# A change to a kernel

A Trainium2 kernel in Tile. Each change is traced through the code before it is run; then its result is given, and at the end why.

## The inputs

From the reference program:

~~~python
kernel_name = 'mk_conv_preact_d4_conv_nhwc64_595e38'
~~~

The reference program's inputs, by name, type and shape:

~~~text
x: float32 [4, 256, 64, 64]
L0_conv_w1a: float32 [256, 256]
L0_conv_b1a: float32 [256]
L0_conv_w2a: float32 [256, 256]
L0_conv_b2a: float32 [256]
L0_conv_w1b: float32 [256, 256]
L0_conv_b1b: float32 [256]
L0_conv_w2b: float32 [256, 256]
L0_conv_b2b: float32 [256]
L0_conv_qkv_w: float32 [768, 256]
L0_conv_qkv_b: float32 [768]
L0_conv_wo_w: float32 [256, 256]
L0_conv_wo_b: float32 [256]
L0_conv_lepe_w: float32 [256, 1, 3, 3]
L0_conv_lepe_b: float32 [256]
L1_conv_w1a: float32 [256, 256]
L1_conv_b1a: float32 [256]
L1_conv_w2a: float32 [256, 256]
L1_conv_b2a: float32 [256]
L1_conv_w1b: float32 [256, 256]
L1_conv_b1b: float32 [256]
L1_conv_w2b: float32 [256, 256]
L1_conv_b2b: float32 [256]
L1_conv_qkv_w: float32 [768, 256]
L1_conv_qkv_b: float32 [768]
L1_conv_wo_w: float32 [256, 256]
L1_conv_wo_b: float32 [256]
L1_conv_lepe_w: float32 [256, 1, 3, 3]
L1_conv_lepe_b: float32 [256]
L2_conv_pe: float32 [4096, 256]
L2_conv_order: int32 [4096]
L2_conv_norm_w: float32 [256]
L2_conv_norm_b: float32 [256]
L2_conv_in_proj_w: float32 [1024, 256]
L2_conv_conv_w: float32 [512, 4]
L2_conv_conv_b: float32 [512]
L2_conv_x_proj_w: float32 [48, 512]
L2_conv_dt_proj_w: float32 [512, 16]
L2_conv_dt_proj_b: float32 [512]
L2_conv_A_log: float32 [512, 16]
L2_conv_D: float32 [512]
L2_conv_out_proj_w: float32 [256, 512]
L3_conv_ln_g: float32 [256]
L3_conv_ln_b: float32 [256]
L3_conv_ln1_g: float32 [64]
L3_conv_ln1_b: float32 [64]
L3_conv_in_proj_w: float32 [64, 256]
L3_conv_conv_w: float32 [128, 4]
L3_conv_conv_b: float32 [128]
L3_conv_x_proj_w: float32 [128, 36]
L3_conv_dt_proj_w: float32 [4, 128]
L3_conv_dt_proj_b: float32 [128]
L3_conv_A_log: float32 [128, 16]
L3_conv_Dparam: float32 [128]
L3_conv_out_proj_w: float32 [128, 64]
L3_conv_skip_scale: float32 [1]
L3_conv_fc1_w: float32 [64, 256]
L3_conv_fc1_b: float32 [256]
L3_conv_fc2_w: float32 [256, 64]
L3_conv_fc2_b: float32 [64]
L3_conv_outc_w: float32 [256, 256]
L3_conv_bn_g: float32 [256]
L3_conv_bn_b: float32 [256]
L3_conv_bn_m: float32 [256]
L3_conv_bn_v: float32 [256]
~~~

## The kernel

This version passes the check below. Parts that the changes do not touch are left out, as marked.

~~~python
from contextlib import ExitStack
import concourse.bass as bass
import concourse.tile as tile
from concourse import mybir
from concourse.masks import make_identity
from concourse._compat import with_exitstack
F32 = mybir.dt.float32
BF16 = mybir.dt.bfloat16
U32 = mybir.dt.uint32
AF = mybir.ActivationFunctionType
ALU = mybir.AluOpType
AX = mybir.AxisListType
ET = mybir.EngineType
PSUM = bass.MemoryType.PSUM
# ... lines 15 to 23 left out
DS = 16
NT = 512
NC = 1024
# ... lines 27 to 35 left out
class Net:
    def __init__(self, tc, ctx):
# ... lines 38 to 55 left out
        pick = const.tile([P, DS], F32, name="pick_f")
        nc.vector.tensor_tensor(pick, self.ident[:, 0:DS], self.ident[:, 32 : 32 + DS], ALU.add)
        self.pick = const.tile([P, DS], BF16, name="pick")
        nc.vector.tensor_tensor(self.pick, pick, self.ident[:, 64 : 64 + DS], ALU.add)
# ... lines 60 to 62 left out
    def attention_layers(self, x, w_drams, v_drams):
        tc, nc = self.tc, self.nc
        with ExitStack() as ctx:
            big = ctx.enter_context(tc.tile_pool(name="at_b", bufs=1, reuse_waits="tile"))
            wp = ctx.enter_context(tc.tile_pool(name="at_w", bufs=1, reuse_waits="tile"))
            norm = ctx.enter_context(tc.tile_pool(name="at_n", bufs=2, reuse_waits="tile"))
# ... lines 69 to 97 left out
            def gn(lay, s, psum, eng=nc.gpsimd):
# ... lines 99 to 103 left out
                    box[tag] = psum().tile([P, NT], F32, tag="mm", name=f"gn_{tag}")
# ... lines 105 to 115 left out
                def center():
                    mean = self.small.tile([P, 8], F32, tag="gn_mean", name="gn_mean")
                    nc.vector.tensor_copy(mean, box["pm"][:, 0:8])
                    lay["xn"][s] = xn = norm.tile([P, 2, 8, S], F32, tag="xn", name="att_xn")
                    eng.tensor_tensor(xn, xs, wide(mean), ALU.subtract)
# ... lines 121 to 138 left out
                return (
                    sums, lambda: columns("pm", box["s1"]), center, square, reduce,
# ... lines 141 to 151 left out
                    box[tag] = psum().tile([P, NT], F32, tag="mm", name=f"gn_{tag}")
# ... lines 153 to 205 left out
            def lepe(lay, s, psum=None, pool=False):
                vec, box, steps = lay["vec"], {}, []
                def tap(m, kh, kw):
# ... lines 209 to 211 left out
                    w, first = vec[:, i : i + 1], kh == 0 and kw == 0
# ... lines 213 to 219 left out
                    def step():
                        out = acc = lep
                        if psum:
                            if first:
                                box[m] = psum.tile([P, NT], F32, tag="lp", name="lp", bufs=1)
                            acc = box[m].rearrange("p (w h) -> p w h", h=S)
                            if kh < 2 or kw < 2:
                                out = acc
                        if first:
                            bias = vec[:, LEPE_B + m : LEPE_B + m + 1]
                            eng.tensor_scalar(out, win, w, bias, ALU.mult, ALU.add)
                        else:
                            eng.scalar_tensor_tensor(out, win, w, acc, ALU.mult, ALU.add)
                    return (weigh, add) if pool and not first else (step,)
                for m in range(2):
                    for kh in range(3):
                        for kw in range(3):
                            steps.extend(tap(m, kh, kw))
                return steps
# ... lines 239 to 387 left out
                        ps = psum.tile([P, NT], F32, tag="mm", name="win_ps")
# ... lines 389 to 400 left out
                ps = psum.tile([P, NT], F32, tag="mm", name="logit_ps")
# ... lines 402 to 413 left out
            def window_phase(lay, work, psum, idx, nxt, taps):
# ... lines 415 to 430 left out
                def indices(i):
                    if 1 < i < n_pair:
                        loads, win = nc.values_load_multi_w_load_instructions(
                            row[0:1, 2 * i : 2 * i + 2, :], engines=[ET.SP], min_val=0,
                            max_val=NW * NW - 1,
                            skip_runtime_bounds_check_because="places among 64 columns",
                        )
                        regs[i] = [win[0:TOPK], win[TOPK:]]
                    elif i < n_pair:
                        regs[i] = []
                        for w in range(2):
                            p = window(i, w)
                            loads, win = nc.values_load_multi_w_load_instructions(
                                idx[p : p + 1, 0:TOPK], engines=[queue(i, w)[1]], min_val=0,
                                max_val=NW * NW - 1,
                                skip_runtime_bounds_check_because="places among 64 columns",
                            )
                            regs[i].append(win)
                def gather(i):
                    if i < n_pair:
                        for w, win in enumerate(regs.pop(i)):
# ... lines 452 to 529 left out
                def values(i):
                    ov[i] = psum.tile([P, 2, 8, 2, 8], F32, tag="ov", name="ov_ps", bufs=1)
                    for w in range(2):
                        t = kv.pop((i, w))
                        for m in range(2):
                            for j in range(2):
                                for h in range(2):
                                    for b in range(2):
                                        p0 = b * 64 + h * 32
                                        c0 = C + m * P + p0
                                        nc.tensor.matmul(
                                            ov[i][p0 : p0 + 32, m, :, w, :],
# ... lines 542 to 574 left out
                begins, mids, ends, left = {}, {}, {}, []
                def plan(steps, *where):
                    for f, (at, i) in zip(steps, where):
                        if i < n_pair:
                            at.setdefault(i, []).append(f)
                        else:
                            left.append(f)
                for s in range(2 if nxt else NW - 1):
                    i = 4 * s + 7
                    plan(stats(s, lambda: psum, nxt), (ends, i), (ends, i + 1), (begins, i + 2),
                         (mids, i + 2), (ends, i + 2), (mids, i + 3), (ends, i + 3),
                         (ends, i + 4), (begins, i + 5), (ends, i + 6), (ends, i + 7))
                for i in range(n_pair):
# ... lines 588 to 590 left out
                    if i:
# ... lines 592 to 595 left out
                        for t in begins.get(i, ()):
# ... lines 597 to 599 left out
                    for t in mids.get(i, ()):
# ... lines 601 to 639 left out
                    for t in ends.get(i, ()):
# ... lines 641 to 647 left out
                def tail(m):
                    def step():
                        if m == 0:
                            own_rows(n_pair - 1)
                        project(NW - 1, m, box["psum"])()
                    return step
# ... lines 654 to 656 left out
            with tc.tile_pool(name="at_p0", bufs=2, space=PSUM, reuse_waits="tile") as psum:
                box = {"psum": psum}
                g = [gn_four(layers[0], s, lambda: box["psum"]) for s in range(2)]
                for step in (g[0][0], g[1][0], g[0][1], g[0][2], g[0][3], g[1][1], g[1][2]):
                    step()
            tail = g[1][3:]
            for i, lay in enumerate(layers):
                with tc.tile_pool(name=f"at_a{i}", bufs=1, reuse_waits="tile") as work, tc.tile_pool(
# ... lines 665 to 679 left out
                with tc.tile_pool(name=f"at_c{i}", bufs=1, reuse_waits="tile") as work, tc.tile_pool(
# ... lines 681 to 691 left out
    def col_stats(self, x, psum):
# ... lines 693 to 696 left out
        def columns(ps, src, first, last):
            nc.tensor.matmul(ps, self.one_ln, src, start=first, stop=last)
# ... lines 699 to 739 left out
                box["pm2"] = psum.tile([P, NT], F32, tag="mm", name="cs_pm2")
            for c in range(2):
                t0 = c * T + n_early + s * NT
                columns(box["pm2"], x[:, t0 : t0 + NT], s + c == 0, s + c == 2)
        def late_squares(s, sq):
            if s == 0:
                box["pv2"] = psum.tile([P, NT], F32, tag="mm", name="cs_pv2")
            for c in range(2):
                columns(box["pv2"], sq[:, c, s * NT : (s + 1) * NT], s + c == 0, s + c == 2)
        def finish():
            total("t1", box["pm2"])
            m, d, v = box["s1"], box["t1"], box["s2"]
            nc.vector.tensor_tensor(m, m, d, ALU.add)
            nc.vector.tensor_scalar(m, m, 1.0 / (2 * S), box["a"], ALU.mult, ALU.add)
            nc.vector.tensor_tensor(m, m, m, ALU.mult)
            nc.vector.scalar_tensor_tensor(v, v, 1.0 / (2 * S), m, ALU.mult, ALU.subtract)
            total("t2", box["pv2"])
            nc.vector.scalar_tensor_tensor(
                v, box["t2"], 1.0 / (2 * S), v, ALU.mult, ALU.add
            )
            return v
# ... lines 761 to 767 stand in the diff
        pb, da, cb, h, hc = {}, {}, {}, {}, {}
        n_slot, n_f32 = len(slots), 2
        def is_apart(i):
            return 0 < i < n_slot and slots[i][1] in apart
        def pieces(i):
            return halves if i == n_slot - 1 else [slice(0, NC)]
        def load_c(i):
            if i < len(slots):
                blk, n = slots[i]
                cb[i] = loop.tile([P, NC], F32, tag="cb", name="cb", bufs=4)
                nc.sync.dma_start(cb[i], blk["cd"][1, n].partition_broadcast(P))
        def load_b(i):
            if is_apart(i):
                blk, n = slots[i]
                pb[i] = loop.tile([P, NC], F32, tag="bb", name="bb", bufs=1)
                nc.sync.dma_start(pb[i], blk["cd"][0, n].partition_broadcast(P))
        def product(i):
            if is_apart(i):
                nc.gpsimd.tensor_tensor(pb[i], slots[i][0]["du"], pb[i], ALU.mult)
        def spread(i):
            if i < len(slots) and not is_apart(i):
                blk, n = slots[i]
                pb[i] = psb.tile([P, NC], F32, tag="pb", name="pb")
                for ss in halves:
# ... lines 792 to 802 left out
        def decay(i, in_psum=False):
            if i < len(slots) and is_apart(i) == in_psum:
                blk, n = slots[i]
                if in_psum:
                    da[i] = psb.tile([P, NC], F32, tag="pb", name="dap")
                else:
                    da[i] = loop.tile([P, NC], F32, tag="da", name="da", bufs=4)
                nc.scalar.activation(da[i], blk["delta"], AF.Exp, scale=blk["a"](n))
        def keep(i):
            if i >= 0 and not slots[i][0]["last"]:
                blk, n = slots[i]
                nc.scalar.activation(blk["state"](n), h[i][:, NC - 1 : NC], AF.Copy)
        def turn(i):
            if i >= 0:
                blk, n = slots[i]
                if n == 0:
                    blk["y"] = psy.tile([P, NC], F32, tag="y", name="y")
                t = hc.pop(i)
                for j in range(NC // P):
                    ss = slice(j * P, j * P + P)
                    nc.tensor.matmul(
                        blk["y"][:, ss], t[:, ss], self.ident, is_transpose=True,
# ... lines 825 to 839 stand in the diff
                        t = slice(ss.start + i * P, ss.start + i * P + P)
                        nc.tensor.matmul(
                            ps[:, i * P : (i + 1) * P], blk["du"][:, t], self.ident,
                            is_transpose=True, start=(i == 0), stop=False,
                        )
                    nc.tensor.matmul(ps, blk["diag_d"], blk["u"][:, ss], start=False, stop=True)
        for i in range(3):
            load_c(i)
        for i in range(4):
            load_b(i)
        for i in range(2):
            spread(i)
        for i in range(3):
            decay(i)
            for f in first[i]:
                f()
        for i in range(2):
            decay(i, True)
            product(i)
# ... lines 859 to 864 stand in the diff
                if ss.start:
                    state = h[i][:, ss.start - 1 : ss.start]
                nc.vector.tensor_tensor_scan(
                    h[i][:, ss], da[i][:, ss], pb[i][:, ss], state, ALU.mult, ALU.add
                )
            product(i + 2)
            hc[i] = loop.tile([P, NC], F32, tag="hc", name="hc", bufs=3)
            for ss in pieces(i):
                nc.gpsimd.tensor_tensor(hc[i][:, ss], h[i][:, ss], cb[i][:, ss], ALU.mult)
            decay(i + 3)
            keep(i - 1)
            load_c(i + 3)
            load_b(i + 4)
            if i >= DS and n != ends[0]:
                end(slots[i - DS][0], n)
            for step in blk["bg"].get(n, ()):
                step()
            if i >= DS and n == ends[0]:
                end(slots[i - DS][0], n)
            spread(i + 2)
            for step in blk["bg"].get(n + 0.5, ()):
                step()
            turn(i - 1)
            decay(i + 2, True)
# ... lines 889 to 895 stand in the diff
    def exp_ln_tables(self):
        self.nc.scalar.preload_act_table_set("natural_log_exp_and_others")
    def rsqrt(self, out, v, bias):
        self.nc.scalar.activation(out, v, AF.Ln, bias=bias)
        self.nc.scalar.activation(out, out, AF.Exp, scale=-0.5)
    def eps_row(self, row, var):
        self.nc.vector.tensor_scalar(
            row, var.rearrange("p (g o) -> p g o", o=1).to_broadcast([P, 32, 2]),
            1e-5, 2e-5, ALU.add, ALU.mult,
        )
        return row.rearrange("p (o g) t -> p o (g t)", o=1).to_broadcast([P, NT // S, S])
    def norm_steps(self, src, dst, erow, gain, shift, psum, keep=None, eng=None):
        nc = self.nc
        eng = eng or nc.gpsimd
        box = {}
        def mean():
            box["pm"] = pm = psum.tile([P, NT], F32, tag="mm", name="ln_pm")
            for c in range(2):
                nc.tensor.matmul(pm, self.one_ln, src()[:, c, :], start=(c == 0), stop=(c == 1))
        def center():
            nc.vector.tensor_tensor(
                dst, src(),
                box["pm"].rearrange("p (o t) -> p o t", o=1).to_broadcast([P, 2, NT]),
                ALU.subtract,
            )
            box["sq"] = sq = keep() if keep else src()
            nc.scalar.activation(sq, dst, AF.Square)
        def deviation():
            pv = psum.tile([P, NT], F32, tag="mm", name="ln_pv")
# ... lines 925 to 940 left out
        return mean, center, deviation, scale, affine
# ... lines 942 to 946 left out
    def scan_consts(self, wp, al, d):
        nc = self.nc
        nb = d.shape[1]
        a_neg = al.rearrange("p (b n) -> p b n", n=DS)
# ... lines 951 to 956 left out
    def delta_steps(self, blk, wdt, work, psum):
        nc = self.nc
        box = {}
        def proj(s):
            if s == 0:
                blk["delta"] = work.tile([P, NC], F32, tag="delta", name="delta")
            ss = slice(s * NT, s * NT + NT)
            box[s] = ps = psum.tile([P, NT], F32, tag="mm", name="dt_ps")
            nc.tensor.matmul(ps, wdt[64:P], blk["bct"][64:P, ss], start=True, stop=True)
            e = blk["delta"][:, ss]
# ... lines 967 to 969 left out
        def add(s):
            e = blk["delta"][:, s * NT : s * NT + NT]
            nc.vector.scalar_tensor_tensor(e, box[s], 0.0, e, ALU.max, ALU.add)
        def times_u(eng=nc.gpsimd):
            blk["du"] = work.tile([P, NC], F32, tag="du", name="du")
            eng.tensor_tensor(blk["du"], blk["delta"], blk["u"], ALU.mult)
        return lambda: proj(0), lambda: add(0), lambda: proj(1), lambda: add(1), times_u
    def table_steps(self, blk, make, project, psum, n_part):
        nc = self.nc
        def proj(s, part):
# ... lines 980 to 991 left out
            if s == 1:
                for i, r in enumerate((64, 96)):
                    nc.sync.dma_start(blk["cd"][i], blk["bct"][r : r + DS, :])
# ... lines 995 to 1009 left out
            ps = psum.tile([P, NT], F32, tag="mm", name="cw_ps")
# ... lines 1011 to 1017 left out
    def mamba_layer(self, x, bridge, pe_dram, w_in, w_cw, w_x, w_dt, w_out, v_dram):
        tc, nc = self.tc, self.nc
        ND = 4
        with ExitStack() as ctx:
            wp = ctx.enter_context(tc.tile_pool(name="m2_w", bufs=1, reuse_waits="tile"))
            work = ctx.enter_context(tc.tile_pool(name="m2_a", bufs=2, reuse_waits="tile"))
            loop = ctx.enter_context(tc.tile_pool(name="m2_b", bufs=2, reuse_waits="tile"))
            dram = ctx.enter_context(tc.tile_pool(name="m2_d", bufs=2, space=DRAM))
            psum = ctx.enter_context(tc.tile_pool(name="m2_p", bufs=2, space=PSUM))
            psb = ctx.enter_context(tc.tile_pool(name="m2_q", bufs=2, space=PSUM))
            psy = ctx.enter_context(tc.tile_pool(name="m2_y", bufs=1, space=PSUM))
# ... lines 1029 to 1038 left out
            win = work.tile([P, 2, NT], F32, tag="zs", name="m2_win", bufs=4)
# ... lines 1040 to 1046 left out
            state = wp.tile([P, ND, DS], F32, name="m2_state")
# ... lines 1048 to 1058 left out
            chunks = [dict(u=[None] * ND, blocks=[]) for _ in range(n_chunk)]
            for k in range(n_chunk):
                for d in range(ND):
                    chunks[k]["blocks"].append(dict(
                        a=lambda n, d=d: a_neg[:, d, n : n + 1],
                        state=lambda n, d=d: state[:, d, n : n + 1],
                        first=(k == 0), last=(k == n_chunk - 1), bg={},
# ... lines 1066 to 1087 left out
            def in_u(k, d, s, i):
                def step():
                    chunk = chunks[k]
                    if s == 0 and i == 0:
                        chunk["u"][d] = work.tile([P, NC], F32, tag="u", name="m2_u", bufs=5)
                        chunk["blocks"][d]["u"] = chunk["u"][d]
                    if i == 0:
                        chunk["ps"] = psum.tile([P, NT], F32, tag="mm", name="u_ps")
                    c = i // 2
                    for j in range(i % 2 * 2, i % 2 * 2 + 2):
                        nc.tensor.matmul(
                            chunk["ps"], wxi(c, j)[:, d * P : (d + 1) * P],
                            chunk["xn"][:, c, s * NT + j : s * NT + j + NT],
                            start=(c == 0 and j == 0), stop=(c == 1 and j == 3),
                        )
                    if i == 3:
                        nc.scalar.activation(
                            chunk["u"][d][:, s * NT : s * NT + NT], chunk["ps"], AF.Identity,
                            bias=vec[:, M2_CB + d : M2_CB + d + 1],
                        )
                return step
# ... lines 1109 to 1112 left out
            def in_z(k, d, s):
                def step():
                    blk = chunks[k]["blocks"][d]
                    if s == 0:
                        blk["zs"] = work.tile([P, NC], F32, tag="zs", name="m2_zs", bufs=4)
                    ps = psum.tile([P, NT], F32, tag="mm", name="z_ps")
                    for c in range(2):
                        nc.tensor.matmul(
                            ps, wz[:, c, d * P : (d + 1) * P],
                            chunks[k]["xn"][:, c, 3 + s * NT : 3 + s * NT + NT],
                            start=(c == 0), stop=(c == 1),
                        )
                    nc.scalar.activation(blk["zs"][:, s * NT : s * NT + NT], ps, AF.Copy)
                return step
            def silu(*what):
                def step():
                    for k, d, key in what:
                        t = chunks[k]["blocks"][d][key]
                        nc.scalar.activation(t, t, AF.Silu)
                    self.exp_ln_tables()
                return step
            def x_proj(k):
                def make():
                    bct = work.tile([P, NC], F32, tag="bct", name="m2_bct", bufs=1)
                    parts = work.tile([P, NC], BF16, tag="parts", name="m2_parts")
                    cd = dram.tile([2, DS, NC], F32, tag="cd", name="m2_cd")
                    for blk in chunks[k]["blocks"]:
# ... lines 1140 to 1146 left out
                return self.table_steps(chunks[k]["blocks"][0], make, project, psum, 2)
            def delta(k, d):
                return self.delta_steps(
                    chunks[k]["blocks"][d], wdt[:, d * P : (d + 1) * P], work, psum
                )
            def out_proj(k, s, m, parts=((0, 1), (2, 3)), in_sum=True):
# ... lines 1153 to 1155 left out
                def proj(ds):
# ... lines 1157 to 1160 left out
                    for d in ds:
                        nc.tensor.matmul(
                            box["ps"], wout[:, d, m * P : (m + 1) * P],
                            chunks[k]["blocks"][d]["zs"][:, s * NT : s * NT + NT],
# ... lines 1165 to 1173 left out
            halves = [norm(0, 0, eng=nc.vector), norm(0, 1, "zs", 4)]
            for fs in zip(*halves):
                for f in fs:
                    f()
            a_neg, diag_d = self.scan_consts(
                wp, vec[:, M2_AL : M2_AL + ND * DS], vec[:, M2_D : M2_D + ND]
            )
            for k in range(n_chunk):
                for d in range(ND):
                    chunks[k]["blocks"][d]["diag_d"] = diag_d[:, d]
            chunk = chunks[0]
            for d in range(ND):
                taps = [vec[:, M2_CW + 4 * d + j : M2_CW + 4 * d + j + 1] for j in range(4)]
                pre = loop.tile([P, NC], F32, tag="h", name="m2_pre", bufs=3)
                u = work.tile([P, NC], F32, tag="u", name="m2_u", bufs=5)
                chunk["u"][d] = chunk["blocks"][d]["u"] = u
                for s in range(0, NC, NT):
                    ps = psum.tile([P, NT], F32, tag="mm", name="pre_ps")
# ... lines 1192 to 1203 left out
                        u[:, 3 - j :], pre[:, 0 : NC - 3 + j], taps[j], u[:, 3 - j :],
                        ALU.mult, ALU.add,
                    )
                if d:
                    nc.scalar.activation(chunk["u"][d - 1], chunk["u"][d - 1], AF.Silu)
            nc.scalar.activation(chunk["u"][ND - 1], chunk["u"][ND - 1], AF.Silu)
            self.exp_ln_tables()
            cwt = work.tile([P, NT], F32, tag="zs", name="m2_cw", bufs=4)
            nc.sync.dma_start(cwt[0:4], w_cw)
            folds = self.fold_taps(wxi, win, cwt, psum)
            nc.sync.dma_start(wz, w_in.rearrange("(k p) n -> p k n", p=P)[:, :, ND * P :])
            nc.sync.dma_start(wout, w_out.rearrange("(k p) n -> p k n", p=P))
            xs0, ds = x_proj(0), delta(0, 0)
            for f in (
                xs0[0], xs0[2], xs0[1], xs0[3], ds[0], ds[1], ds[2], ds[3],
                lambda: ds[4](nc.vector),
            ):
                f()
            stats, late_stats = self.col_stats(x, psum)
            for k in range(n_chunk):
                more = k + 1 < n_chunk
                bg = [blk["bg"] for blk in chunks[k]["blocks"]]
# ... lines 1226 to 1244 stand in the diff
                if more:
                    put(3, (0, 1), z3)
                else:
                    put(2, (10, 11), z3)
                if more:
                    if k == 0:
                        put(0, (0,), (lambda: begin(1),))
# ... lines 1252 to 1260 stand in the diff
                        h0 = self.later(lambda k=k: norm(k + 2, 0), 8)
                        put(3, (4, 6, 7, 14, 15), h0[:5])
                        chunks[k + 1]["late"] = ((0, 1, 2), h0[5:])
                    if k:
                        put(0, *chunks[k]["late"])
                    u = all_u(k + 1)
                    put(1, range(5, 16), u[:11])
                    put(2, range(14), u[11:25])
                    put(3, (1, 2, 3, 4, 5, 5, 6), u[25:])
                    xs = x_proj(k + 1)
                    put(2, (13,), (silu((k + 1, 0, "u"), (k + 1, 1, "u"), (k + 1, 2, "u"),
# ... lines 1272 to 1278 stand in the diff
                    sums, about, square, squares, early_squares = stats
                    def square_into(i):
                        tag, bufs = ("pe", 1) if i % 2 else ("u", 5)
                        square(i, work.tile([P, NC], F32, tag=tag, name="cs_sq", bufs=bufs))
                    for i in range(6):
                        put(1 + (13 + i) // DS, ((13 + i) % DS,), (lambda i=i: sums(i),))
                        put(2 + (12 + i) // DS, ((12 + i) % DS,), (lambda i=i: square_into(i),))
                        put(2 + (13 + i) // DS, ((13 + i) % DS,), (lambda i=i: squares(i),))
                    put(2, (3,), (about,))
                    put(3, (3,), (early_squares,))
                    for i in range(4):
                        at = (6 + 2 * i, 7 + 2 * i)
                        put(3, at, out_proj(k, i // 2, i % 2, ((0, 1, 2),)))
            xn = bridge.tile([P, 2, NC + 3], F32, tag="w0", name="m3_xn")
            rs = bridge.tile([P, NC], F32, tag="w1", name="m3_rs")
            first = slice(0, NT), slice(NT, NC)
            xs3 = x.rearrange("p (c t) -> p c t", c=2)
            box3 = {}
            def mean3(s):
                if s == 0:
                    nc.gpsimd.memset(xn[:, :, 0:3], 0.0)
                    box3["pm"] = psb.tile([P, NC], F32, tag="pb", name="ln_pm")
                for c in range(2):
                    nc.tensor.matmul(
                        box3["pm"][:, first[s]], self.one_ln, xs3[:, c, first[s]],
                        start=(c == 0), stop=(c == 1),
                    )
            def center(s):
                ss = first[s]
                nc.vector.tensor_tensor(
                    xn[:, :, 3 + ss.start : 3 + ss.stop], xs3[:, :, ss],
                    box3["pm"][:, ss].rearrange("p (o t) -> p o t", o=1).to_broadcast([P, 2, NT]),
                    ALU.subtract,
# ... lines 1312 to 1320 stand in the diff
            def square3(ss):
                nc.scalar.activation(
                    sq3[:, :, ss], xn[:, :, 3 + ss.start : 3 + ss.stop], AF.Square
                )
            sq = work.tile([P, 2, NC + 3], F32, tag="xn", name="cs_sq")
            pv = psb.tile([P, NC], F32, tag="pb", name="ln_pv")
            for s in range(2):
                if s == 0:
                    square3(first[0])
                for m in range(2):
                    for f in out_proj(n_chunk - 1, s, m, ((ND - 1,),), False):
                        f()
                late_square(s, sq)
            square3(first[1])
            for f in (late_sums, lambda s: late_squares(s, sq)):
                for s in range(2):
                    f(s)
            for s in range(2):
                for c in range(2):
                    nc.tensor.matmul(
                        pv[:, first[s]], self.one_ln, sq3[:, c, first[s]], start=(c == 0),
                        stop=False,
# ... lines 1343 to 1345 left out
            for ss in first:
                nc.tensor.matmul(pv[:, ss], self.one_ln, erow, start=False, stop=True)
            for ss in first:
                self.rsqrt(rs[:, ss], pv[:, ss], 0.0)
            return xn, rs, wi, erow
    def later(self, make, n):
        box = []
        def step(i):
            def run():
                if not box:
                    box.extend(make())
                box[i]()
            return run
        return [step(i) for i in range(n)]
    def grouped_mamba_layer(self, x, bridge, begun, ws_dram, outc_dram, v_dram, out_b, load):
        tc, nc = self.tc, self.nc
        w_in, w_cw, w_x, w_dt, w_out, w_f1, w_f2 = ws_dram
        with ExitStack() as ctx:
            wp = ctx.enter_context(tc.tile_pool(name="m3_w", bufs=1, reuse_waits="tile"))
            work = ctx.enter_context(tc.tile_pool(name="m3_a", bufs=2, reuse_waits="tile"))
            loop = ctx.enter_context(tc.tile_pool(name="m3_b", bufs=2, reuse_waits="tile"))
            dram = ctx.enter_context(tc.tile_pool(name="m3_d", bufs=2, space=DRAM))
            psum = ctx.enter_context(tc.tile_pool(name="m3_p", bufs=2, space=PSUM))
            psb = ctx.enter_context(tc.tile_pool(name="m3_q", bufs=2, space=PSUM))
            psy = ctx.enter_context(tc.tile_pool(name="m3_y", bufs=1, space=PSUM))
# ... lines 1371 to 1396 left out
            chunks = [dict(blocks=[]) for _ in range(n_chunk)]
            for k in range(n_chunk):
                for q in range(4):
                    chunks[k]["blocks"].append(dict(
                        a=lambda n: a_neg[:, 0, n : n + 1],
                        state=lambda n, q=q: state[:, q, n : n + 1],
                        first=(k == 0), last=(k == n_chunk - 1), bg={},
                    ))
            state = wp.tile([P, 4, DS], F32, name="m3_state")
# ... lines 1406 to 1422 left out
                return [psum.tile([P, NT], F32, tag="mm", name=name) for g in range(2)]
            def in_u(k, c, s, i):
                def step():
                    pair = chunks[k]["blocks"][2 * c : 2 * c + 2]
                    if s == 0 and i == 0:
                        for blk in pair:
                            blk["u"] = work.tile([P, NC], F32, tag="u", name="m3_u", bufs=3)
                    if i == 0:
                        chunks[k]["ups"] = two("u_ps")
                    for j in (2 * i, 2 * i + 1):
                        for g, r in enumerate((lower, upper)):
                            nc.tensor.matmul(
                                chunks[k]["ups"][g], wxi[r, j, :],
                                chunks[k]["xn"][r, c, s * NT + j : s * NT + j + NT],
                                start=(j == 0), stop=(j == 3),
                            )
                    if i == 1:
                        for g, blk in enumerate(pair):
                            nc.scalar.activation(
                                blk["u"][:, s * NT : s * NT + NT], chunks[k]["ups"][g],
                                AF.Identity, bias=vec[:, M3_CB : M3_CB + 1],
                            )
                return step
            def in_z(k, c, s):
                def step():
                    pair = chunks[k]["blocks"][2 * c : 2 * c + 2]
                    if s == 0:
                        for blk in pair:
                            blk["zs"] = work.tile([P, NC], F32, tag="zs", name="m3_zs", bufs=4)
                    ps = two("z_ps")
                    for g, r in enumerate((lower, upper)):
                        nc.tensor.matmul(
                            ps[g], wz[r], chunks[k]["xn"][r, c, 3 + s * NT : 3 + s * NT + NT],
                            start=True, stop=True,
                        )
                    for g, blk in enumerate(pair):
                        nc.scalar.activation(blk["zs"][:, s * NT : s * NT + NT], ps[g], AF.Copy)
                return step
            def silu_of(blk, key):
                nc.scalar.activation(blk[key], blk[key], AF.Silu)
            def silu(k, c, key, also=()):
                def step():
                    for blk in chunks[k]["blocks"][2 * c : 2 * c + 2]:
                        silu_of(blk, key)
                    for f in also:
                        f()
                    self.exp_ln_tables()
                return step
            def x_proj(k, q):
                blk = chunks[k]["blocks"][q]
                def make():
                    blk["bct"] = work.tile([P, NC], F32, tag="bct", name="m3_bct", bufs=1)
                    blk["parts"] = work.tile([P, NC], BF16, tag="parts", name="m3_parts")
                    blk["cd"] = dram.tile([2, DS, NC], F32, tag="cd", name="m3_cd")
# ... lines 1477 to 1479 left out
            def delta(k, q):
                return self.delta_steps(chunks[k]["blocks"][q], wdt, work, psum)
            def mlp(k, c, s):
                ss = slice(s * NT, s * NT + NT)
                box = {}
                def out_proj():
                    ps = psum.tile([P, NT], F32, tag="mm", name="m_ps")
                    for g, r in enumerate((lower, upper)):
                        nc.tensor.matmul(
                            ps[r], wout, chunks[k]["blocks"][2 * c + g]["zs"][:, ss],
# ... lines 1490 to 1495 left out
                    pv = psum.tile([P, NT], F32, tag="mm", name="m_pv")
# ... lines 1497 to 1501 left out
                def hidden(f):
                    box["ps"] = two("f1_ps")
                    for g, r in enumerate((lower, upper)):
# ... lines 1505 to 1521 left out
                def fc2(f):
# ... lines 1523 to 1530 left out
                    for g, r in enumerate((lower, upper)):
# ... lines 1532 to 1544 left out
            def out_conv(k, s, m, func=AF.Identity):
                def step():
                    ps = psum.tile([P, NT], F32, tag="mm", name="oc_ps")
                    for c in range(2):
                        nc.tensor.matmul(
                            ps, woc[:, c, m * P : (m + 1) * P],
                            chunks[k]["xo", c][:, s : s + NT], start=(c == 0), stop=(c == 1),
                        )
                    if s == 0 and m == 0:
                        chunks[k]["yo"] = work.tile([P, 4, NT], F32, tag="hid", name="yo", bufs=1)
                    nc.scalar.activation(
                        yo(k, s, m), ps, func, bias=bnb[:, m : m + 1], scale=bns[:, m : m + 1]
                    )
                return step
# ... lines 1559 to 1564 left out
            def out(k, s, m, eng=nc.gpsimd):
                def step():
                    t0 = k * NC + s
                    xs = x[:, m * T + t0 : m * T + t0 + NT]
                    eng.tensor_tensor(yo(k, s, m), xs, yo(k, s, m), ALU.add)
                    nc.sync.dma_start(out_b[m * P : (m + 1) * P, t0 : t0 + NT], yo(k, s, m))
                return step
# ... lines 1572 to 1574 left out
            first = slice(0, NT), slice(NT, NC)
# ... lines 1576 to 1585 left out
            def product(ss):
                first_ps.append(psb.tile([P, 2, NT], F32, tag="pb", name="pre_ps"))
                for g, r in enumerate((lower, upper)):
# ... lines 1589 to 1594 left out
            def evict(g, s):
                blk = chunks[0]["blocks"][g]
                if s == 0:
                    pre[g] = loop.tile([P, NC], F32, tag="h", name="m3_pre", bufs=3)
                    blk["u"] = work.tile([P, NC], F32, tag="u", name="m3_u", bufs=3)
                u, bias = blk["u"][:, first[s]], vec[:, M3_CB : M3_CB + 1]
                nc.scalar.activation(pre[g][:, first[s]], first_ps[s][:, g], AF.Copy)
                if g:
                    nc.vector.tensor_scalar(
                        u, pre[g][:, first[s]], taps[3], bias, ALU.mult, ALU.add
# ... lines 1605 to 1609 left out
            def convolve(g, s):
                u = chunks[0]["blocks"][g]["u"]
                for j in range(3):
                    d = 3 - j
                    lo, hi = max(d, first[s].start), first[s].stop
# ... lines 1615 to 1618 left out
            for ss in first:
# ... lines 1620 to 1622 left out
            a_neg, diag_d = self.scan_consts(
                wp, vec[:, M3_AL : M3_AL + DS], vec[:, M3_D : M3_D + 1]
# ... lines 1625 to 1633 left out
            for c in chunks:
                for blk in c["blocks"]:
# ... lines 1636 to 1640 left out
            for s in range(2):
                t = chunks[0]["blocks"][0]["u"][:, first[s]]
                nc.scalar.activation(t, t, AF.Silu)
            self.exp_ln_tables()
            xs0, ds0 = x_proj(0, 0), delta(0, 0)
            for f in xs0[:2]:
                f()
            for s in range(2):
                evict(1, s)
                convolve(1, s)
            for f in (*ds0[:4], lambda: ds0[4](nc.vector)):
                f()
            f1b = wp.tile([P, 2], F32, name="m3_f1b")
            pf = psum.tile([P, NT], F32, tag="mm", name="pf")
            for f in range(2):
                nc.tensor.matmul(
                    pf[:, f : f + 1], wf1[0:64, f * P : (f + 1) * P],
                    vec[0:64, M3_L1B : M3_L1B + 1], start=True, stop=True,
                )
            nc.vector.tensor_tensor(f1b, pf[:, 0:2], vec[:, M3_F1B : M3_F1B + 2], ALU.add)
            nc.vector.tensor_scalar(wf1, wf1, vec[:, M3_L1G : M3_L1G + 1], None, ALU.mult)
            nc.vector.tensor_tensor(bns, bns, vec[:, M3_BG : M3_BG + 2], ALU.mult)
            bnb = wp.tile([P, 2], F32, name="m3_bnb")
            nc.vector.tensor_tensor(bnb, bns, vec[:, M3_BM : M3_BM + 2], ALU.mult)
            nc.vector.tensor_tensor(bnb, vec[:, M3_BB : M3_BB + 2], bnb, ALU.subtract)
            pairs = [(k, c) for k in range(n_chunk) for c in range(2)]
            late = []
            for i, (k, c) in enumerate(pairs):
                even, odd = chunks[k]["blocks"][2 * c : 2 * c + 2]
# ... lines 1670 to 1675 stand in the diff
                more = c == 1 and k + 1 < n_chunk
# ... lines 1677 to 1683 stand in the diff
                if i:
                    m0, m1 = mlp(*pairs[i - 1], 0), mlp(*pairs[i - 1], 1)
                    put(even, (5, 6, 7, 10, 11, 11.5, 12, 13), m0)
                    put(even, (6, 7, 8), m1)
                    if c == 0:
                        put(even, (14, 15, 15.5), m1[3:])
                        put(odd, (0, 1), m1[6:])
                    elif i + 1 < len(pairs):
                        put(odd, (15,), m1[3:])
# ... lines 1693 to 1699 stand in the diff
                    put(even, (1, 2), [lambda ss=ss: scale(1, ss, nc.gpsimd) for ss in first])
                    put(even, (3, 3), [lambda ss=ss: affine(1, ss) for ss in first])
                    also = [lambda blk=odd: silu_of(blk, "u")]
                if i == 0:
                    put(even, (12, 13, 14, 15), folds)
                put(even, (3 if i else 5,), (silu(k, c, "zs", also),))
                if c == 1 and k:
                    put(even, (4, 5, 6, 7), [out(k - 1, *sm) for sm in outs])
                    put(even, (8,), [lambda k=k: load(slice((k - 1) * NC, k * NC))])
                if c == 0 and k:
                    put(odd, (9, 12, 15), [out_conv(k - 1, *sm) for sm in outs[:3]])
                    late.append(((0,), [out_conv(k - 1, *outs[3])]))
                if i + 1 < len(pairs):
                    nk, ncol = pairs[i + 1]
# ... lines 1714 to 1724 stand in the diff
            for s in range(2):
                ps = psum.tile([P, NT], F32, tag="mm", name="m_ps")
                for blk, r in zip(pair, (lower, upper)):
                    nc.tensor.matmul(ps[r], wout, blk["zs"][:, first[s]], start=True, stop=True)
                nc.scalar.activation(sq[s][:, 0, :], ps, AF.Square)
                nc.scalar.activation(sq[s][:, 1, :], ps, AF.Copy)
            for s in range(2):
                pv = psum.tile([P, NT], F32, tag="mm", name="m_pv")
                nc.tensor.matmul(pv, self.one_half, sq[s][:, 0, :], start=True, stop=True)
                self.rsqrt(sq[s][:, 0, :], pv, self.eps)
                nc.vector.tensor_tensor(sq[s][:, 1, :], sq[s][:, 1, :], sq[s][:, 0, :], ALU.mult)
            hid = {}
            for s in range(2):
                for f in range(2):
                    ps = psb.tile([P, 2, NT], F32, tag="pb", name="f1_ps")
                    for g, r in enumerate((lower, upper)):
                        nc.tensor.matmul(
                            ps[:, g], wf1[r, f * P : (f + 1) * P], sq[s][r, 1, :],
                            start=True, stop=True,
                        )
                    hid[s, f] = work.tile(
                        [P, 2, NT], F32, tag="du" if s else "delta", name="hid_t"
# ... lines 1747 to 1749 left out
            for s in range(2):
                ps = psum.tile([P, NT], F32, tag="mm", name="f2_ps")
# ... lines 1752 to 1755 left out
                for f in range(2):
                    for g, r in enumerate((lower, upper)):
# ... lines 1758 to 1761 left out
                nc.scalar.activation(
                    xo[:, first[s]], ps, AF.Identity, bias=vec[:, M3_F2B : M3_F2B + 1]
# ... lines 1764 to 1770 left out
def net_kernel(ctx, tc, a, out):
# ... lines 1772 to 1783 left out
    for b in range(NB):
# ... lines 1785 to 1787 left out
        with tc.tile_pool(name="bridge", bufs=1, reuse_waits="tile") as bridge:
# ... lines 1789 to 1796 left out
def _layout(inputs):
# ... lines 1798 to 1817 left out
    def x_columns(w, r):
        dt, b, c = w[:, :r], w[:, r : r + DS], w[:, r + DS :]
        zero = np.zeros((len(w), P), np.float32)
        b0 = np.concatenate([b, zero[:, :DS]], axis=1)
        return np.concatenate([b0, b0, b0, c, dt, zero[:, r:DS]], axis=1)
# ... lines 1823 to 1827 left out
    a["m2_x"] = x_columns(g["x_proj_w"].T, DS)
# ... lines 1829 to 1864 left out
~~~

## The check

Each version is built for the chip and then run in the instruction-level simulator with its race detector on. The run must end, and the outputs must be finite and agree with the reference within bounds. A version can fail by a data race, a semaphore race, a deadlock, NaN or inf, wrong values, a read of memory that it has not written, or a refusal by the build. The simulator fills memory that was never written with NaN and refuses most reads of bytes that still belong to an earlier tile. Tile gives a tile its slot at its first write; tiles of one tag take their slots in the order in which the code first writes them, while other ready work may be reordered; a deadlock over slots is found when the kernel is built.

## Change 1, to the kernel above

~~~diff
--- before.py
+++ after.py
@@ -761,7 +761,7 @@
         return (sums, about, square, squares, early_squares), (
             late_square, late_sums, late_squares, finish
         )
-    def scan_blocks(self, blocks, loop, psum, psb, psy, apart, ends, first, last={}):
+    def scan_blocks(self, blocks, loop, psum, psb, psy, apart, ends, gates, first, last={}):
         nc = self.nc
         slots = [(blk, n) for blk in blocks for n in range(DS)]
         halves = [slice(s, s + NT) for s in range(0, NC, NT)]
@@ -825,15 +825,17 @@
                         start=(n == 0 and ss.start % NT == 0),
                         stop=(n == DS - 1 and ss.stop % NT == 0),
                     )
+        def gate(blk, n):
+            for j, (ss, at) in enumerate(zip(halves, gates)):
+                if n == at:
+                    nc.vector.tensor_tensor(
+                        blk["zs"][:, ss], blk["out", j], blk["zs"][:, ss], ALU.mult
+                    )
         def end(blk, n):
             if n == ends[0]:
                 for ss in halves:
                     nc.scalar.activation(blk["du"][:, ss], blk["y"][:, ss], AF.Copy)
             for j, (ss, first) in enumerate(zip(halves, ends[1:])):
-                if n == first + 1:
-                    nc.vector.tensor_tensor(
-                        blk["zs"][:, ss], blk["out", j], blk["zs"][:, ss], ALU.mult
-                    )
                 if n == first:
                     blk["out", j] = ps = psum.tile([P, NT], F32, tag="mm", name="fin_ps")
                     for i in range(NT // P):
@@ -859,6 +861,10 @@
         for i, (blk, n) in enumerate(slots):
             if not is_apart(i):
                 nc.vector.tensor_tensor(pb[i], blk["du"], pb[i], ALU.mult)
+            for step in blk["bg"].get(("between", n), ()):
+                step()
+            if i >= DS:
+                gate(slots[i - DS][0], n)
             h[i] = loop.tile([P, NC], F32, tag="h", name="h", bufs=3)
             for ss in pieces(i):
                 state = 0.0 if blk["first"] else blk["state"](n)
@@ -889,7 +895,8 @@
             for d in (pb, da, cb):
                 del d[i]
         turn(n_slot - 1)
-        for n in range(ends[2] + 2):
+        for n in range(max(gates) + 1):
+            gate(blocks[-1], n)
             end(blocks[-1], n)
             for f in last.get(n, ()):
                 f()
@@ -1226,19 +1233,22 @@
                 def put(d, where, steps):
                     for i, f in zip(where, steps):
                         bg[d].setdefault(i, []).append(f)
+                def soft(d, places, steps):
+                    p0, a0, p1, a1, du = places
+                    put(d, (p0, ("between", a0), p1, ("between", a1), du), steps)
                 if k == 0:
                     put(0, (2, 3, 4, 5), folds)
                 if k:
                     for i, where in enumerate(((3, 4, 5), (6, 7, 8), (9, 10, 11), (12, 13, 14))):
                         put(0, where, out_proj(k - 1, i // 2, i % 2))
-                put(0, (9, 10, 11, 12, 12), delta(k, 1))
+                soft(0, (9, 11, 11, 13, 13), delta(k, 1))
                 put(0, (14, 15), (in_z(k, 0, 0), in_z(k, 0, 1)))
                 put(1, (1.5,), (silu((k, 0, "zs")),))
-                put(1, (6, 7, 8, 9, 10), delta(k, 2))
+                soft(1, (6, 8, 8, 11, 11), delta(k, 2))
                 put(1, (11, 12), (in_z(k, 1, 0), in_z(k, 1, 1)))
                 put(1, (14,), (silu((k, 1, "zs")),))
-                at = (6, 7, 8, 9, 10) if more else (5, 6, 7, 8, 9)
-                put(2, at, delta(k, 3))
+                at = (6, 8, 8, 10, 10) if more else (5, 7, 7, 9, 9)
+                soft(2, at, delta(k, 3))
                 at = (10, 11) if more else (8, 9)
                 put(2, at, (in_z(k, 2, 0), in_z(k, 2, 1)))
                 z3 = in_z(k, 3, 0), in_z(k, 3, 1)
@@ -1252,9 +1262,9 @@
                         put(0, (0, 0, 1, 3, 4, 5, 6, 7), self.later(lambda: norm(1, 0), 8))
                     h1 = self.later(lambda k=k: norm(k + 1, 1), 8)
                     if k:
-                        put(0, (2, 4, 5, 7, 8, 13, 14, 15), h1)
+                        put(0, (2, 4, 5, 7, ("between", 9), 13, 14, 15), h1)
                     else:
-                        put(0, (7, 8, 9, 12, 13, 14, 15), h1[:7])
+                        put(0, (7, 8, 9, 12, ("between", 14), 14, 15), h1[:7])
                         put(1, (1,), h1[7:])
                     if k + 2 < n_chunk:
                         put(3, (3,), (lambda k=k: begin(k + 2),))
@@ -1272,7 +1282,7 @@
                                         (k, 2, "zs")),))
                     put(3, (7,), (silu((k + 1, 3, "u"), (k, 3, "zs")),))
                     put(3, (7, 8, 8, 9), xs)
-                    put(3, (10, 11, 11, 12, 12), delta(k + 1, 0))
+                    soft(3, (10, 12, 11, 13, 13), delta(k + 1, 0))
                     put(3, (10, 11, 12, 13), xs[4:])
                 else:
                     put(2, (13,), (silu((k, 2, "zs"), (k, 3, "zs")),))
@@ -1312,9 +1322,9 @@
                 )
             self.scan_blocks(
                 [blk for c in chunks for blk in c["blocks"]], loop, psum, psb, psy, (0, 5, 10),
-                (1, 2, 4), (xs0[4:6], (), xs0[6:]),
+                (1, 2, 4), (4, 6), (xs0[4:6], (), xs0[6:]),
                 {1: [lambda: mean3(0)], 2: [lambda: center(0)], 4: [lambda: mean3(1)],
-                 5: [lambda: center(1)]},
+                 6: [lambda: center(1)]},
             )
             late_square, late_sums, late_squares, finish = late_stats
             sq3 = work.tile([P, 2, NC + 3], F32, tag="xn", name="ln_sq")
@@ -1670,6 +1680,9 @@
                 def put(blk, where, steps):
                     for i, f in zip(where, steps):
                         blk["bg"].setdefault(i, []).append(f)
+                def soft(blk, places, steps):
+                    p0, a0, p1, a1, du = places
+                    put(blk, (p0, ("between", a0), p1, ("between", a1), du), steps)
                 for where, steps in late:
                     put(even, where, steps)
                 late = []
@@ -1677,7 +1690,7 @@
                 if more:
                     h0, h1 = (self.later(lambda k=k, s=s: norm(k + 1, s), 5) for s in range(2))
                     put(even, (0,), (lambda k=k: begin(k + 1),))
-                    put(even, (0, 1, 4, 5, 6), h0)
+                    put(even, (0, ("between", 2), 4, 5, 6), h0)
                     put(even, (14, 15), h1)
                     put(odd, (1, 2, 3), h1[2:])
                 put(even, (4, 5, 9, 11, 12, 13) if i else (6, 7, 9, 11, 12, 13), x_proj(k, 2 * c + 1))
@@ -1693,7 +1706,7 @@
                         late.append(((0, 0.5, 1, 1), m1[4:]))
                     else:
                         put(odd, (3, 4, 4.5, 5, 6), m1[3:])
-                put(even, (7, 9, 8, 9, 10) if i else (9, 10, 10, 11, 11), delta(k, 2 * c + 1))
+                soft(even, (7, 9, 8, 10, 10) if i else (9, 11, 10, 12, 12), delta(k, 2 * c + 1))
                 also = [lambda k=k: out_silu(k - 1)] if c == 1 and k else []
                 if i == 0:
                     put(even, (1, 2), [in_z(0, 0, s) for s in range(2)])
@@ -1714,11 +1727,11 @@
                     put(odd, (4, 5, 6, 7), all_u(nk, ncol))
                     put(odd, (7,), (silu(nk, ncol, "u"),))
                     put(odd, (8, 8, 8, 9, 10, 11), x_proj(nk, 2 * ncol))
-                    put(odd, (9, 11, 10, 11, 12), delta(nk, 2 * ncol))
+                    soft(odd, (9, 11, 10, 12, 12), delta(nk, 2 * ncol))
                     put(odd, (13, 14), [in_z(nk, ncol, s) for s in range(2)])
             self.scan_blocks(
                 [blk for c in chunks for blk in c["blocks"]], loop, psum, psb, psy, (0, 4, 8),
-                (1, 2, 2), (xs0[2:4], (), xs0[4:]),
+                (1, 2, 2), (5, 6), (xs0[2:4], (), xs0[4:]),
             )
             k, pair = n_chunk - 1, chunks[-1]["blocks"][2:]
             sq = [work.tile([P, 2, NT], F32, tag="sq", name="m_sq") for s in range(2)]
~~~

### Trace

1. The diff in order:
 - The `scan_blocks` signature gains `gates`.
 - A new `gate` takes the `zs *= out` multiply out of `end`. It touches the `mm` PSUM tiles `fin_ps` and the `zs` tiles.
 - The slot loop runs `("between", n)` steps and `gate` after the `pb` product and before the scan.
 - The tail loop becomes `range(max(gates) + 1)`.
 - In the m2 layer, `soft` re-places the `delta` steps, one `h1` step moves to a between key, and the call adds `(4, 6)` and moves `center(1)` from 5 to 6.
 - In the m3 layer, `soft` is used likewise, one `h0` step moves to between 2, and the call adds `(5, 6)`.

2. Are the call arguments aligned? The signature is `apart, ends, gates, first, last`. m2 passes `(0, 5, 10), (1, 2, 4), (4, 6), (xs0[4:6], (), xs0[6:]), {...}`; m3 passes `(0, 4, 8), (1, 2, 2), (5, 6), (...)`. Both printed calls match.

3. Does `gate` read `blk["out", j]` before it exists? `end` sets it at `n == first`. In m2, j=0 is set at n=2 and gated at n=4; j=1 is set at n=4 and gated at n=6. In m3 both are set at n=2 and gated at 5 and 6. In the loop, `slots[i - DS][0]` with the same n names the preceding block in both calls. In the tail, m2 and m3 both run n=0..6, so the gates at 4, 5 and 6 are all reached. `center(1)` at key 6 is reached too, after `mean3(1)` at 4. The operands are fp32, one in PSUM and one in SBUF; the Trainium skill's PSUM page allows VectorE one PSUM tensor input.

4. Does any consumer read `zs` before its multiply? m2 chunk k≥1, block 0: `out_proj(k-1, 0, 0)` sits at (3, 4, 5), and blocks (2, 3) are read by its second step at 4. The gate for half 0 runs at the head of iteration 4 and `bg[4]` runs later, so the multiply precedes the read. Half 1 is first read at 9 or 10, after the gate at 6. Last chunk: `out_proj` over blocks 0, 1, 2 in block 3 begins at 6 for half 0 and at 10 for half 1; block 2 is gated at 4 and 6. m3: `m0` begins at 5 and `m1` at 6, both in integer `bg`, after the gates at the head of 5 and 6. The final MLP follows the whole tail.

5. Is `zs` already passed through Silu before the gate? In m2, block 0's Silu is at block 1, 1.5; blocks 1 and 2 have it at 14 and 13 of their own block; block 3 has it at 7, or at block 2's 13 in the last chunk. m3 has it at even 3 or 5 for both blocks of the pair. All precede the following block's gates.

6. Is `delta` complete before `decay` reads it? The latest second add is `("between", 13)`. In iteration 13, `decay(i + 3)` would name the next block's n=0, but 0 is in `apart`, so that call does nothing. n=0 is read by `decay(i + 2, True)` at the end of 14 and n=1 by `decay(i + 3)` in 14. `du` at `bg[13]` precedes `product(i + 2)` in 14. In m3 the latest places are 12 and 12. The order within each `soft` also holds: (10, 12, 11, 13, 13) projects at 10 and 11, adds at the heads of 12 and 13, then forms `du`. Nothing is read early.

7. Moved norm steps: m2 `h1[4]` is at between 9 for k≥1, after `h1[3]` at 7 and before `h1[5]` at 13. For k=0 it is at between 14, after 12 and ahead of `bg[14]`, which holds `h1[5]`. m3 `h0[1]` is at between 2, after 0 and before 4. The sequence is preserved; the bodies of m2's `norm` are left out.

8. Slots of `mm` in m2, bufs=2. Block 1 of a chunk with `more`: `fin1` lives 4 to the head of 6, a u group 5–8, p0 from 6 to the head of 8, p1 from 8 to the head of 11, the next u group 9–12, `in_z` 11 and 12. Never more than two are open. Block 2: u group 1–4, `fin0` 2 to the head of 4, `fin1` 4 to the head of 6, u group 5–8, p0 6–8, p1 8–10, u group 9–12, `in_z` 10 and 11: two again. Block 3: a u group ends at 3, `fin0` 2–4, the next u group 4–6, `fin1` 4–6; then p0 10–12 and p1 11–13 fill both. Block 0 for k≥1: `fin0` 2–4, `out_proj` 3–5, `fin1` 4–6, then 6–8, and so on. The code order alone suffices where the printed tiles show it.

9. Slots in m3: both `fin_ps` are written at n=2 and now held to 5 and 6. Does a third `mm` tile come earlier? Yes: the odd block's `put(odd, (4, 5, 6, 7), all_u(nk, ncol))` opens `two("u_ps")` at 4; even `x_proj` writes at 4; and in the last odd block `m1[3:]` starts at 3, its bodies partly left out. So `u_ps` group 1 needs `fin1`'s release, that is, the gate of iteration 6.

10. Is that a cycle? In strict code order it would be: `spread(6)` is in iteration 4 after `bg[4]`, and VectorE's `pb[6]` product, needing it, stands ahead of the gate in iteration 6. But only `mm` first writes must keep their order. `spread(6)` writes tag `pb`, so it is ready work that can pass the held `u_ps` matmul; equally, the gate reads only `fin_ps` (written at 2, before any blocked tile) and a finished `zs`, so it can pass the `pb` product. By data, `gate` depends on no later `mm` tile: `fin_ps` is built from `du`, `u`, `diag_d` and the identity, and `zs` was finished in an earlier half. No true cycle exists; the cost is a delay in `u_ps`. In the even block, `deviation` and `x_proj` at 4 wait similarly on gates with no dependence on them.

11. Buffer lifetimes of `du`, `u`, `delta`: `du` forms at most two slots later than before, while the previous block's `du` and `u` are last read by `end` at 4 (m2) or 2 (m3). m3's `u` tiles (bufs=3) are opened at odd 4 and 6, after the even block's last read at 2. These reuses stay ordered behind their readers.

12. Weighing: every moved read follows its writer, and no access is left outside Tile's own dependencies. The riskiest new access is m3's `gate` at 5 and 6 holding both `mm` slots past `u_ps` at 4. It is closed by `blk["zs"][:, ss], blk["out", j], blk["zs"][:, ss], ALU.mult`, whose inputs wait on nothing behind the held tiles. The remaining risk is a deadlock at build should the scheduler fail to move ready work past them. The forecast is a pass.

Verdict before the run: it passes the check (chance of passing: 77 in 100).

### Result

The version deadlocked.

~~~text
DeadlockException: Deadlock detected!
Tile u_ps_19702 (needed by I-19704, InstMatmult from kernel.py::1444) is waiting for a slot of tag 'mm' of pool 'm3_p' (bufs=2); all of that tag's slots are held by fin_ps_19651, u_ps_19701.
Tile cb_19780 (needed by I-19781, InstDMACopy from kernel.py::778) is waiting for a slot of tag 'cb' (without tag= or offset=, a tile's tag is its name) of pool 'm3_b' (bufs=4); all of that tag's slots are held by cb_19675, cb_19695, cb_19725, cb_19754.
If the tiles on a line above must be live at the same time, raise bufs= for their tag or give some of them another tag.
  line 1874, in kernel: with _tile.TileContext(nc) as tc:
~~~

## Trying a fix

Steps 9 and 10 found this cycle; step 10 wrongly trusted reordering. `fin_ps_19651` awaits gate 6, behind product 6 and its `spread(6)`, which follows the `u_ps_19702` matmul; cb_19780 is downstream. Both gates must precede `bg[3]`, since the last odd block's `m1[3:]` likely takes slots there.

~~~diff
--- before.py
+++ after.py
@@ -1732,5 +1732,5 @@
             self.scan_blocks(
                 [blk for c in chunks for blk in c["blocks"]], loop, psum, psb, psy, (0, 4, 8),
-                (1, 2, 2), (5, 6), (xs0[2:4], (), xs0[4:]),
+                (1, 2, 2), (3, 3), (xs0[2:4], (), xs0[4:]),
             )
             k, pair = n_chunk - 1, chunks[-1]["blocks"][2:]
~~~

Both `fin_ps` tiles are written at 2 and now multiplied at the head of 3, ahead of every `bg[3]` and `bg[4]` step; product 3 needs only `spread(3)` from iteration 1. The tail's `range(4)` reaches both gates, and Silu on `zs` is earlier. The remaining risk is a later `mm` wait: the longer-held `dt_ps` tiles could meet a left-out step near 9 to 12. Their printed neighbours leave room, so a pass is likely. Chance of passing: 85 in 100.

The patched version passed the check.

The pass confirms that releasing both `fin_ps` tiles in iteration 3 cures the fault; the patched version was not run on a chip. It gives up m3's later gates at 5 and 6, but `gate` stays between product and scan. "Both gates must precede `bg[3]`" is not shown for every block: a gate at 5 needs `spread(5)`, which stands in iteration 3 ahead of `bg[4]`, so the `u_ps` tiles at 4 do not hold it back. But `spread(5)` follows `bg[3]`, so in the last odd block a gate at 5 depends on whether `m1[3:]` takes slots there. That, and the room beside `dt_ps`, rest on left-out lines.

## Why change 1 failed

The check states that a tile gets its slot at its first write and that tiles of one tag keep their order; it says only that other ready work may be reordered. Under `tc.manual_schedule()`, as in this kernel's layers, each engine keeps its work in code order, so a release is not safe when it waits for an instruction that is queued behind the waiting tile's write, as the gate of iteration 6 waits for product 6 and `spread(6)`. Standing later in the code is not enough: the gate at 5 also stands after `bg[4]`, yet the message shows its slot passed on to `u_ps_19701`. Before the change the multiply ran at `n == first + 1`, iteration 3 in m3, ahead of that iteration's `bg` steps. That no reordering broke the cycle is inferred from the deadlock.

On a chip. The build stops while the instructions are being ordered, so no program exists and nothing reaches a chip.

The trace in hindsight. Step 9 found the right tiles and step 10 wrote out the cycle, then dismissed it: "No true cycle exists; the cost is a delay in `u_ps`." It took the lack of a data dependence as proof that `spread(6)` and the gate would be moved ahead of the blocked work. That ready work may be reordered does not promise that it will be.

Step 12 listed the deadlock as remaining risk but ranked it below a pass. Its claim that the hold on both `mm` slots "is closed" by the gate's inputs fails for the same reason: the inputs could be ready while the gate's place in the order was not reached.

Step 10's likening of the even block to this case, "wait similarly on gates", was left unchecked; the message names only the `u_ps` case. The patched version moves both gates to 3 for even and odd blocks alike.

Step 11 is wrong that m3's `u` tiles are opened at odd 4 and 6: `in_u` makes both under `if s == 0 and i == 0:`, in one step. That slip does not bear on the deadlock.

To carry over. When a change moves the last read of a tile to a later place, check whether the next tile of that tag, while it waits for the slot, holds back an instruction that the read waits for, by its data or behind earlier work on its own engine. Do not count on the scheduler to reorder out of such a cycle where `tc.manual_schedule()` orders the engines.
